# A change to a kernel

A Trainium2 kernel in raw Bass. Each change is traced through the code before it is run; then its result is given, and at the end why.

## The inputs

From the reference program:

~~~python
kernel_name = 'mk_pixart_seq_d2_seqx_r8_2d73e1'
~~~

The reference program's inputs, by name, type and shape:

~~~text
x: float32 [2, 512, 128]
cond_1024: float32 [2, 128]
ctx_1024: float32 [2, 77, 128]
L0_xcond_W_mod: float32 [128, 768]
L0_xcond_b_mod: float32 [768]
L0_xcond_W_qkv: float32 [128, 384]
L0_xcond_b_qkv: float32 [384]
L0_xcond_W_proj: float32 [128, 128]
L0_xcond_b_proj: float32 [128]
L0_xcond_W_qc: float32 [128, 128]
L0_xcond_b_qc: float32 [128]
L0_xcond_W_kvc: float32 [128, 256]
L0_xcond_b_kvc: float32 [256]
L0_xcond_W_cproj: float32 [128, 128]
L0_xcond_b_cproj: float32 [128]
L0_xcond_W_mlp1: float32 [128, 512]
L0_xcond_b_mlp1: float32 [512]
L0_xcond_W_mlp2: float32 [512, 128]
L0_xcond_b_mlp2: float32 [128]
L1_xcond_w_ada: float32 [128, 1152]
L1_xcond_b_ada: float32 [1152]
L1_xcond_w_qkv: float32 [128, 384]
L1_xcond_b_qkv: float32 [384]
L1_xcond_w_so: float32 [128, 128]
L1_xcond_b_so: float32 [128]
L1_xcond_w_q: float32 [128, 128]
L1_xcond_b_q: float32 [128]
L1_xcond_w_kv: float32 [128, 256]
L1_xcond_b_kv: float32 [256]
L1_xcond_w_co: float32 [128, 128]
L1_xcond_b_co: float32 [128]
L1_xcond_w_m1: float32 [128, 1024]
L1_xcond_b_m1: float32 [1024]
L1_xcond_w_m2: float32 [512, 128]
L1_xcond_b_m2: float32 [128]
~~~

## The kernel

This version passes the check below. Parts that the changes do not touch are left out, as marked.

~~~python
from contextlib import ExitStack
import numpy as np
import concourse.bass as bass
from concourse import mybir
ALU = mybir.AluOpType
ACT = mybir.ActivationFunctionType
F32 = mybir.dt.float32
BF16 = mybir.dt.bfloat16
AX_X = mybir.AxisListType.X
B, N, C, S = 2, 512, 128, 77
H, D = 16, 8
P = 128
NT = N // P
SHIFT, WIN = 32, 64
SCALE = float(np.float32(1.0) / np.sqrt(np.float32(D)))
# ... lines 16 to 19 left out
G = 4
NG = H // G
HH = 8
# ... lines 23 to 28 stand in the diff
MODS = (6, 9)
HID = 512
NC_ = HID // P
VECS = {}
# ... lines 33 to 37 left out
    VECS[_name] = _at
    _at += _n
NV = _at
# ... lines 41 to 48 left out
def rooms_in_turns():
    ring = {"M": ["M0", "M1"], "X": ["X0", "X1"], "W": ["W0", "W1"], "Y": ["X0", "X1", "M1"]}
    count, used, turn = {kind: 0 for kind in ring}, {}, {}
    def use(kind, *key):
        if kind in ring:
            room = ring[kind][count[kind] % len(ring[kind])]
            count[kind] += 1
        else:
            room = kind
        turn[key] = (room, used.get(room, 0))
        used[room] = used.get(room, 0) + 1
    use("M", "vecs")
    for n in range(2):
# ... lines 62 to 76 stand in the diff
            use("W", "qkv", layer, b, "v")
        if layer == 0:
            use("M", "ctxT")
# ... lines 80 to 86 stand in the diff
                        use("Y", "max", t, q)
                    if q < 2 and 0 <= t - LOOK < UNITS:
                        use("W", "sT", 0, t - LOOK, q)
# ... lines 90 to 94 left out
                    use("M0", "gates", t)
                if t == 3:
# ... lines 97 to 106 stand in the diff
                if u < B * NT:
                    for half in range(2):
                        use("W", "sT", 1, u, half)
                if 1 <= u <= B * NT:
# ... lines 111 to 122 stand in the diff
            if 1 <= e <= HALVES:
                for part in range(2):
                    use("X", "pT", layer, e - 1, part)
            if e % 2 == 0 and 1 <= e // 2 <= B * NT:
# ... lines 127 to 148 stand in the diff
    with ExitStack() as ctx:
        def sb(name, shape, dt=F32):
# ... lines 151 to 162 left out
        def open_room(pe, *key):
            r, t = TURN[key]
            if t:
                pe.wait_ge(free[r], t)
            return room(*key)
        def filled(ins_, *key):
            ins_.then_inc(full[TURN[key][0]], 1)
        def read_room(eng, *key):
            r, t = TURN[key]
            eng.wait_ge(full[r], t + 1)
            return room(*key)
        def freed(ins_, *key):
            ins_.then_inc(free[TURN[key][0]], 1)
        def wait_full(eng, *key):
            r, t = TURN[key]
            eng.wait_ge(full[r], t + 1)
        def wait_read(eng, *key):
            r, t = TURN[key]
            eng.wait_ge(free[r], t + 1)
# ... lines 182 to 185 left out
        cols = sb("cols", [P, NV])
        cols_dh = sb("cols_dh", [P, NV])
        W = {}
# ... lines 189 to 225 left out
        kcT = sb("kcT", [P, 2, B, S])
        kblk = sb("kblk", [P, B, H, S])
# ... lines 228 to 239 stand in the diff
        mx = sb("mx", [P, 3, G * NT])
        mxw = sb("mxw", [P, B, H, NT])
# ... lines 242 to 244 left out
        pT = big
        pcT = big[0:S, :, :].rearrange("p k (h t) -> p k h t", h=H)
        gT = big[:, :, :].rearrange("p b (c t) -> p b c t", c=NC_)
        rden = sb("rden", [P, 2, SLOTS])
        o = res[:, :, 0, :].rearrange("p b (i c) -> p b i c", c=C)
        oT = res[:, :, 1, :]
        cmax = sb("cmax", [P, 2, HH])
        sc = gates[:, :, :].rearrange("p (k n) c -> p k (n c)", k=2)[:, :, 0:HH * S]
        top = sb("top", [P, 2, HH, 16])
        left = sb("left", [P, 2, HH * S])
# ... lines 255 to 261 stand in the diff
        s_vecs = sem("vecs_loaded")
        s_vecs1 = sem("vecs_of_L1_loaded")
        s_ctx = sem("ctx_loaded")
        s_w = {n: sem(f"loaded_{n}") for n in W}
# ... lines 266 to 287 left out
        s_scr = each("scratch_written")
        s_stack = [each(f"stack_loaded{b}_", NG) for b in range(B)]
# ... lines 290 to 294 left out
        s_top = sem("top_steps")
        s_left = sem("left_ready")
        s_diff = sem("diff_ready")
        s_ex = sem("cross_exp")
        s_pr = sem("cross_weights_ready")
        s_pvd = sem("pv_done")
# ... lines 301 to 328 left out
        def stack_traffic(sp, layer, b):
            sp.wait_ge(s_parts[b], 2 * layer + 2)
            sp.dma_start(scr_q[layer, b].rearrange("(j d) (h t) -> (d h) j t", j=3, h=H),
                         qp[:, b, :, :]).then_inc(s_scr[b], 16)
            for copy in range(3):
                sp.dma_start(scr_k[layer, b, :, copy].rearrange("i d (h t) -> (d h) i t", h=H),
                             kp[:, b, :, :]).then_inc(s_scr[b], 16)
            sp.wait_ge(s_scr[b], 64 * (layer + 1))
            for g in range(NG):
                w = G * N
                rows = scr_q[layer, b][:, g * w:(g + 1) * w]
                sp.dma_start(QS[b][0:ROWS, G * g:G * (g + 1), :],
                             bass.AP(rows.tensor, rows.offset, [[0, 3]] + [list(a) for a in rows.ap])
                             ).then_inc(s_stack[b][g], 16)
                sp.dma_start(KS[b][0:ROWS, G * g:G * (g + 1), :],
                             scr_k[layer, b].rearrange("i j d n -> (i j d) n")[:, g * w:(g + 1) * w]
                             ).then_inc(s_stack[b][g], 16)
        def max_rows(sp, layer, b, h0, nh, k, slot, sem_, done):
            sp.wait_ge(s_ms, done)
            n = nh * NT
            for j in range(3):
# ... lines 350 to 363 stand in the diff
                for stack, row, first, n in ((KS[b], krow, ROWS, 5), (QS[b], qrow, ROWS + 3, 2)):
                    for r in range(n):
# ... lines 366 to 402 left out
        def _(pool):
# ... lines 404 to 422 left out
            def ln_rstd(n, b):
                pool.wait_ge(s_ve[b], n + 1)
                pool.tensor_tensor(rstd[:, b, :], vareps[:, b, :], minus_half[:, 0:NT], ALU.pow).then_inc(s_rstd[b], 1)
            def permute_qk(layer):
                pool.wait_ge(s_w[f"wqkv{layer}"], 16)
                for n in range(2):
                    pool.tensor_copy(wqk[:, layer, n * C:(n + 1) * C].rearrange("p (d h) -> p d h", h=H),
                                     W[f"wqkv{layer}"][:, n * C:(n + 1) * C].rearrange("p (h d) -> p d h", d=D))\
                        .then_inc(s_wqk, 1)
            def split_k(layer, b):
                wait_read(pool, "qkv", layer, b, "k")
                pool.tensor_tensor(res[:, b, 1, :], kf[:, b, :], kp[:, b, 0, :], ALU.subtract).then_inc(s_kres[b], 1)
                pool.wait_ge(s_kmid[b], layer + 1)
                pool.tensor_tensor(kp[:, b, 2, :], res[:, b, 1, :], kp[:, b, 1, :], ALU.subtract)\
                    .then_inc(s_parts[b], 1)
            def gate_outputs():
# ... lines 439 to 457 left out
            def add_bias(n, b):
                pool.wait_ge(s_gw[n], gw_done(n))
                pool.wait_ge(s_hat[b], n + 1)
                pool.tensor_tensor(x[:, b, :, :], x[:, b, :, :],
                                   gb[:, n, b, :].unsqueeze(1).broadcast_to([P, NT, C]), ALU.add)\
                    .then_inc(s_xb[b], 1)
            def ctx_blocks(layer):
                pool.wait_ge(s_const, 4)
                wait_read(pool, "kc", layer)
                if layer:
                    wait_read(pool, "out", 1, B - 1)
                for b in range(B):
                    pool.tensor_tensor(kblk[:, b, :, :], kcT[:, layer, b, :].unsqueeze(1).broadcast_to([P, H, S]),
                                       mask16[:, :].unsqueeze(2).broadcast_to([P, H, S]), ALU.mult)\
                        .then_inc(s_kblk, 1)
            pool.wait_ge(s_mh, 1)
            for b in range(B):
                ln_rstd(0, b)
# ... lines 476 to 519 stand in the diff
            wait_read(act, "vecs")
            act.activation(half_tanh[:, :], cols[:, VECS["cond"]:NV], ACT.Tanh, scale=0.5).then_inc(s_ht, 1)
            def ln_out(n, b):
                ps = read_room(act, "lnT", n, b)
                if n == 1:
                    ins_ = act.activation(hT[:, b, :], ps, ACT.Copy)
                else:
                    layer, k = n // 3, n % 3
                    shift = (0, 3)[k // 2] if layer == 0 else 3 * k
                    if k == 0:
# ... lines 530 to 536 stand in the diff
                act.activation(kf[:, b, :], ps, ACT.Identity, bias=cols_dh[:, c:c + 1])
                if layer:
                    act.wait_ge(s_scr[b], 64)
                freed(act.activation(kp[:, b, 0, :], ps, ACT.Identity, bias=cols_dh[:, c:c + 1]), "qkv", layer, b, "k")
# ... lines 541 to 552 stand in the diff
                if n >= 2:
                    wait_full(act, kind + "T", layer, n - 2)
                freed(act.activation(oraw[:, n % 2, :], ps, ACT.Copy), kind, layer, n)
            def oT_out(m, b):
                ps = read_room(act, "oT", m, b)
                ins_ = act.activation(oT[:, b, :], ps, ACT.Copy)
                freed(ins_, "oT", m, b)
# ... lines 560 to 569 stand in the diff
                    for n in range(3):
                        ps = read_room(act, "wide", n)
# ... lines 572 to 582 left out
                    for n in range(3):
                        ps = read_room(act, "gates", n)
                        k = min(4, len(GATES) * B - 4 * n)
                        freed(act.activation(gates[:, 4 * n:4 * n + k, :],
# ... lines 587 to 606 stand in the diff
                        wait_read(act, "sc", 0, e)
                        if e >= 2:
                            wait_full(act, "pT", 0, e - 2, 1)
                        act.activation(pr[:, k, :], sc[:, k, :], ACT.Exp).then_inc(s_ex, 1)
                    if layer == 1 and e < HALVES:
                        ps = read_room(act, "sc", 1, e)
                        if e >= 2:
                            act.wait_ge(s_diff, e - 1)
# ... lines 615 to 618 left out
                    if layer == 1 and 1 <= e <= HALVES:
                        f, k = e - 1, (e - 1) % 2
                        act.wait_ge(s_diff, f + 1)
                        if f >= 2:
                            wait_full(act, "pT", 1, f - 2, 1)
                        act.activation(pr[:, k, :], diff[:, k, :], ACT.Exp).then_inc(s_ex, 1)
                        act.wait_ge(s_left, f + 1)
                        if f >= 2:
                            act.wait_ge(s_pr, f - 1)
                        act.activation(taken[:, k, :], left[:, k, :], ACT.Exp, scale=-1.0, bias=negbig[:, 0:1])\
                            .then_inc(s_ex, 1)
# ... lines 630 to 651 stand in the diff
                            v = VECS["L0_b_mlp1"] + c
# ... lines 653 to 662 stand in the diff
            state = {"rden": 0, "ms": 0}
            def ln_stats(n, b):
# ... lines 665 to 677 left out
                dve.tensor_scalar(vareps[:, b, :], mv[:, b, :, 1], EPS, None, ALU.add).then_inc(s_ve[b], 1)
            def ln_norm(n, b):
                dve.wait_ge(s_rstd[b], n + 1)
                for i in range(NT):
                    last = dve.tensor_scalar(xhat[:, b, i, :], x[:, b, i, :], mv[:, b, i, 0:1], rstd[:, b, i:i + 1],
                                             ALU.subtract, ALU.mult)
                last.then_inc(s_hat[b], 1)
            def q_out(layer, b):
# ... lines 686 to 699 left out
            def v_out(layer, b):
# ... lines 701 to 704 left out
                for i in range(NT):
                    ins_ = dve.tensor_tensor(V[:, b, i, :, 0:D],
# ... lines 707 to 709 left out
            def split_max(n, rows, key):
# ... lines 711 to 717 left out
                ins_ = dve.scalar_tensor_tensor(out=mres[0:rows, :], in0=ps, scalar=-1.0,
# ... lines 719 to 737 left out
            def residual(n, b):
                ps = read_room(dve, "out", n, b)
                dve.wait_ge(s_xb[b], n + 1)
                ins_ = dve.tensor_tensor(x[:, b, :, :], ps.rearrange("p (i c) -> p i c", c=C), x[:, b, :, :], ALU.add)
                freed(ins_, "out", n, b)
# ... lines 743 to 763 left out
            dve.tensor_scalar(cve[:, :], cmv[:, :, 1], EPS, None, ALU.add).then_inc(s_cst, 1)
            dve.wait_ge(s_vecs, 16 * sum(name[:2] != "L1" for name in VECS))
            dve.wait_ge(s_vecs1, 16 * sum(name[:2] == "L1" for name in VECS))
# ... lines 767 to 774 left out
            dve.scalar_tensor_tensor(out=silu2[:, :], in0=half_tanh[:, :], scalar=1.0, in1=cols[:, VECS["cond"]:NV],
                                     op0=ALU.add, op1=ALU.mult).then_inc(s_sil, 1)
# ... lines 777 to 792 stand in the diff
                        dve.tensor_scalar(chat[:, c, :], ctxt[:, c, :], cmv[:, c, 0:1], crstd[:, c:c + 1],
                                          ALU.subtract, ALU.mult).then_inc(s_chat, 1)
                for b in range(B):
                    v_out(layer, b)
                if layer == 0:
                    for l2 in range(2):
                        ps = read_room(dve, "vc", l2)
                        for b in range(B):
                            ins_ = dve.tensor_tensor(vc[:, l2, b, :, 0:D],
                                                     ps[0:S, b * C:(b + 1) * C].rearrange("p (h d) -> p h d", d=D),
# ... lines 803 to 809 stand in the diff
                        for q in range(NT):
                            if t < HEADS:
                                ps = read_room(dve, "max", t, q)
# ... lines 813 to 818 left out
                        j = t - LOOK - 1
# ... lines 820 to 829 stand in the diff
                                      "maxw", b, i, half)
                        split_max(B * NG + b, H * NT, ("mT", 1, b))
# ... lines 832 to 846 stand in the diff
                        ps = read_room(dve, "sc", 0, e)
                        pv3 = ps.rearrange("p (a n) -> p a n", a=2)[:, :, 0:HH * S // 2]\
# ... lines 849 to 852 left out
                        if e >= 2:
                            dve.wait_ge(s_ex, e - 1)
# ... lines 855 to 858 left out
                    if layer == 1 and e < HALVES:
                        wait_read(dve, "sc", 1, e)
                        if e >= 2:
                            dve.wait_ge(s_ex, HALVES + 2 * (e - 1))
                            dve.wait_ge(s_diff, e - 1)
                        base = 3 * HH * e
                        row = lambda t, h: t[:, k, S * h:S * (h + 1)]
                        for h in range(HH):
                            dve.max(top[:, k, h, 0:8], row(sc, h)).then_inc(s_top, 1)
                        for h in range(HH):
                            dve.wait_ge(s_top, base + h + 1)
                            dve.match_replace(out=row(left, h), in_to_replace=top[:, k, h, 0:8],
                                              in_values=row(sc, h), imm_value=-BIG).then_inc(s_top, 1)
                        for h in range(HH):
                            dve.wait_ge(s_top, base + HH + h + 1)
                            dve.max(top[:, k, h, 8:16], row(left, h)).then_inc(s_top, 1)
                        for h in range(HH):
                            dve.wait_ge(s_top, base + 2 * HH + h + 1)
                            ins_ = dve.match_replace(out=row(left, h), in_to_replace=top[:, k, h, 8:16],
                                                     in_values=row(left, h), imm_value=-BIG)
                        ins_.then_inc(s_left, 1)
                    if e >= 5 and e % 2:
# ... lines 881 to 902 stand in the diff
            def ln_T(n, b):
                ps = open_room(pe, "lnT", n, b)
                pe.wait_ge(s_hat[b], n + 1)
                for i in range(NT):
                    last = pe.transpose(ps[:, i * P:(i + 1) * P], xhat[:, b, i, :], ident[:, :])
                filled(last, "lnT", n, b)
            def qk(layer, b):
                if b == 0:
                    pe.wait_ge(s_w[f"wqkv{layer}"], 16)
                    pe.wait_ge(s_wqk, 2 * (layer + 1))
                wait_read(pe, "lnT", 3 * layer, b)
# ... lines 914 to 924 left out
            def o_turn(m, b, *last_pv):
                ps = open_room(pe, "oT", m, b)
                wait_read(pe, *last_pv)
                for i in range(NT):
                    last = pe.transpose(ps[:, i * P:(i + 1) * P], o[:, b, i, :], ident[:, :])
                filled(last, "oT", m, b)
            def project(n, m, b):
                ps = open_room(pe, "out", n, b)
                wait_read(pe, "oT", m, b)
                pe.wait_ge(s_gw[n], B * ((1 if OUTS[n][3] else 0) + 1))
                if not OUTS[n][3]:
                    pe.wait_ge(s_w[OUTS[n][0]], 16)
                for i in range(NT):
                    last = pe.matmul(ps[:, i * C:(i + 1) * C], oT[:, b, i * P:(i + 1) * P], gw[n, b][:, :],
                                     start=True, stop=True)
                filled(last, "out", n, b)
            def mlp_out(n, b):
                ps = open_room(pe, "out", n, b)
                pe.wait_ge(s_gw[n], B * (NC_ + 1))
                for c in (NC_ - 2, NC_ - 1):
                    wait_read(pe, *(("mlp", 0, b, c) if n == 2 else ("mlpb", b, c)))
                for i in range(NT):
                    for c in range(NC_):
                        last = pe.matmul(ps[:, i * C:(i + 1) * C], gT[:, b, c, i * P:(i + 1) * P],
                                         gw[n, b][:, c * C:(c + 1) * C], start=(c == 0), stop=(c == NC_ - 1))
                filled(last, "out", n, b)
# ... lines 951 to 993 left out
            def sT_L0(j, half):
                n, kt = divmod(j, NT)
# ... lines 996 to 1005 left out
            def pv_L0(j):
                n, kt = divmod(j, NT)
# ... lines 1008 to 1042 left out
            def cross_turn(layer, e):
                pe.wait_ge(*((s_ex, e + 1) if layer == 0 else (s_pr, e + 1)))
# ... lines 1045 to 1050 left out
            def cross_pv(layer, s):
                b, i = steps[s]
                if s == 0:
                    wait_read(pe, "vc", layer)
                ps = open_room(pe, "pvc", layer, s)
                for h in range(H):
# ... lines 1057 to 1074 stand in the diff
                    v(layer, b)
                if layer == 0:
                    ps = open_room(pe, "ctxT")
# ... lines 1078 to 1083 left out
                    for l2 in range(2):
                        w = W[f"wkv{l2}"]
                        ps = open_room(pe, "kc", l2)
                        pe.wait_ge(s_w[f"wkv{l2}"], 16)
                        filled(pe.matmul(ps[:, 0:B * S], w[:, 0:C], ctxT[:, l2, :], start=True, stop=True), "kc", l2)
                        ps = open_room(pe, "vc", l2)
                        for b in range(B):
# ... lines 1091 to 1097 stand in the diff
                                max_L0(t, q)
                            if q < 2 and 0 <= t - LOOK < UNITS:
# ... lines 1100 to 1106 left out
                            gate_rows(t)
                        if t == 3:
# ... lines 1109 to 1120 stand in the diff
                                    for w in range(2):
                                        t0 = i * P + w * WIN
# ... lines 1123 to 1128 left out
                    for u in range(B * NT + 2):
# ... lines 1130 to 1141 left out
                        if 1 <= u <= B * NT:
# ... lines 1143 to 1146 left out
                            for half in range(2):
                                wait_read(pe, "sT", 1, u - 1, half)
# ... lines 1149 to 1167 stand in the diff
                    if 1 <= e <= HALVES:
                        cross_turn(layer, e - 1)
                    if e % 2 == 0 and 1 <= e // 2 <= B * NT:
# ... lines 1171 to 1199 stand in the diff
        "L0_xcond_W_mlp1", "L0_xcond_b_mlp1", "L0_xcond_W_mlp2", "L0_xcond_b_mlp2",
        "L1_xcond_w_ada", "L1_xcond_b_ada", "L1_xcond_w_qkv", "L1_xcond_b_qkv", "L1_xcond_w_so", "L1_xcond_b_so",
# ... lines 1202 to 1218 left out
~~~

## The check

Each version is built for the chip and then run in the instruction-level simulator with its race detector on. The run must end, and the outputs must be finite and agree with the reference within bounds. A version can fail by a data race, a semaphore race, a deadlock, NaN or inf, wrong values, a read of memory that it has not written, or a refusal by the build. The simulator fills memory that was never written with NaN and refuses most reads of bytes that still belong to an earlier tile.

## Change 1, to the kernel above

~~~diff
--- before.py
+++ after.py
@@ -23,6 +23,9 @@
 HEADS = B * H
 UNITS = B * NG * NT
 LOOK = G + 3
+STEPS = HEADS + LOOK + 2
+T_OUT = UNITS // B + LOOK + 2
+U_OUT = NT + 1
 HALVES = B * NT * 2
 QUAD = 32
 SLOTS, DV = 16, D + 1
@@ -62,15 +65,14 @@
         use("W", "wide", n)
     use("M", "mods", 0)
     for layer in range(2):
-        if layer == 0:
-            for b in range(B):
+        for b in range(B):
+            if layer == 0:
                 use("M", "lnT", 0, b)
         for b in range(B):
+            if layer == 1 and b == 1:
+                use("W", "lnT", 3, 1)
             use("M", "qkv", layer, b, "q")
             use("X", "qkv", layer, b, "k")
-            if layer == 1 and b == 0:
-                use("M", "out", 2, 1)
-                use("W", "lnT", 3, 1)
         if layer == 0:
             use("W", "wide", 2)
         for b in range(B):
@@ -80,7 +82,7 @@
             for l2 in range(2):
                 use("M", "kc", l2)
                 use("M", "vc", l2)
-            for t in range(HEADS + LOOK + 2):
+            for t in range(STEPS):
                 j = t - LOOK - 1
                 for q in range(NT):
                     if t < HEADS:
@@ -97,10 +99,14 @@
                     use("M0", "mods", 1)
                 if j > 0 and j % NT == 0:
                     use("Y", "pvT", 0, j // NT - 1)
+                for at, key in ((T_OUT, ("oT", 0, 0)), (T_OUT + 2, ("out", 0, 0)),
+                                (T_OUT + 5, ("lnT", 1, 0)), (T_OUT + 7, ("qc", 0, 0))):
+                    if t == at:
+                        use("Y", *key)
         else:
             for b in range(B):
-                for i in range(NT):
-                    for half in range(2):
+                for half in range(2):
+                    for i in range(NT):
                         use("X", "maxw", b, i, half)
                 use("M1", "mT", 1, b)
             for u in range(B * NT + 2):
@@ -111,12 +117,10 @@
                     use("M0", "pv", 1, u - 1)
                 if u >= 2:
                     use("M1", "pvT", 1, u - 2)
-        for b in range(B):
-            use("M", "oT", 2 * layer, b)
-            use("M", "out", 3 * layer, b)
-        for b in range(B):
-            use("M", "lnT", 3 * layer + 1, b)
-            use("M", "qc", layer, b)
+                for at, key in ((U_OUT, ("oT", 2, 0)), (U_OUT + 1, ("out", 3, 0)),
+                                (U_OUT + 3, ("lnT", 4, 0)), (U_OUT + 4, ("qc", 1, 0))):
+                    if u == at:
+                        use("X", *key)
         for e in range(-1, HALVES + 3):
             if e + 1 < HALVES:
                 use("W", "sc", layer, e + 1)
@@ -127,22 +131,28 @@
                 use("M0", "pvc", layer, e // 2 - 1)
             if e % 2 == 0 and e >= 4:
                 use("M1", "pvcT", layer, e // 2 - 2)
-        for b in range(B):
-            use("M", "oT", 2 * layer + 1, b)
-            use("M", "out", 3 * layer + 1, b)
-        for b in range(B):
-            use("M", "lnT", 3 * layer + 2, b)
-        for b in range(B):
-            for c in range(NC_):
-                if b == 1 and c == 2:
-                    use("M", "out", 3 * layer + 2, 0)
-                use("X", "mlp", layer, b, c)
-                if layer == 1:
-                    use("W", "mlpb", b, c)
+            for at, key in ((-1, ("oT", 2 * layer, 1)), (1, ("out", 3 * layer, 1)),
+                            (3, ("lnT", 3 * layer + 1, 1)), (5, ("qc", layer, 1)),
+                            (11, ("oT", 2 * layer + 1, 0)), (13, ("out", 3 * layer + 1, 0)),
+                            (15, ("lnT", 3 * layer + 2, 0))):
+                if e == at:
+                    use("M1", *key)
+            if e > HALVES:
+                for c in (0, 1) if e == HALVES + 1 else (2, 3):
+                    use("X", "mlp", layer, 0, c)
+                    if layer == 1:
+                        use("W", "mlpb", 0, c)
+        use("M", "oT", 2 * layer + 1, 1)
+        use("M", "out", 3 * layer + 1, 1)
+        use("M", "out", 3 * layer + 2, 0)
+        use("M", "lnT", 3 * layer + 2, 1)
+        for c in range(NC_):
+            use("X", "mlp", layer, 1, c)
+            if layer == 1:
+                use("W", "mlpb", 1, c)
         if layer == 0:
             use("W", "lnT", 3, 0)
-        else:
-            use("M", "out", 5, 1)
+        use("M", "out", 3 * layer + 2, 1)
     return turn
 TURN = rooms_in_turns()
 def build(nc, ins, out):
@@ -228,12 +238,13 @@
         vc = sb("vc", [S, 2, B, H, DV])
         xhat = sb("xhat", [P, B, NT, C])
         hT = sb("hT", [P, B, N])
-        oraw = hT
         qf = sb("qf", [P, B, N])
         kf = xhat[:, :, :, :].rearrange("p b i c -> p b (i c)")
         res = sb("res", [P, B, 2, N])
         qp = sb("qp", [P, B, 3, N], BF16)
         kp = sb("kp", [P, B, 3, N], BF16)
+        oraw = qp[:, :, :, :].rearrange("p b j t -> p (b j t)").bitcast(F32)[:, 0:2 * N]\
+            .rearrange("p (k t) -> p k t", k=2)
         QS = [sb(f"QS{b}", [ROWS + 5, H, N], BF16) for b in range(B)]
         KS = [sb(f"KS{b}", [ROWS + 5, H, N], BF16) for b in range(B)]
         V = sb("V", [P, B, NT, H, DV])
@@ -255,7 +266,7 @@
         diff = early1[:, :].rearrange("p (k n) -> p k n", k=2)
         pr = sb("pr", [P, 2, HH * S])
         taken = early0[:, :].rearrange("p (k n) -> p k n", k=2)
-        sa = qf
+        sa = [[qf[:, b, :], kf[:, b, :]] for b in range(B)]
         scr_q = nc.dram_tensor("scr_q", [2, B, 3 * D, H * N], BF16, kind="Internal").ap()
         scr_k = nc.dram_tensor("scr_k", [2, B, 3, 3, D, H * N], BF16, kind="Internal").ap()
         s_x = each("x_loaded")
@@ -350,14 +361,11 @@
                 sp.dma_start(QS[b][ROWS + j:ROWS + j + 1, h0:h0 + nh, :].rearrange("j h (i t) -> j (h i) t", t=P),
                              mparts[0:n, slot, j, :]).then_inc(sem_, 16)
         def pv_done(eng, k):
-            if k < UNITS:
-                n, kt = divmod(k, NT)
-                if kt == NT - 1:
-                    wait_full(eng, "pv", 0, n)
-                else:
-                    eng.wait_ge(s_pvd, n * (NT - 1) + kt + 1)
+            n, kt = divmod(k, NT)
+            if kt == NT - 1:
+                wait_full(eng, "pv", 0, n)
             else:
-                wait_full(eng, "pv", 1, k - UNITS)
+                eng.wait_ge(s_pvd, n * (NT - 1) + kt + 1)
         def constant_rows(sp):
             sp.wait_ge(s_const, 10)
             for b in range(B):
@@ -476,44 +484,46 @@
             pool.wait_ge(s_cst, 2 * B + 1)
             pool.tensor_tensor(crstd[:, :], cve[:, :], minus_half[0:S, 0:B], ALU.pow).then_inc(s_crs, 1)
             permute_qk(0)
-            for layer in range(2):
-                if layer == 1:
-                    for b in range(B):
-                        ln_rstd(3, b)
+            for b in range(B):
+                split_k(0, b)
+            ctx_blocks(0)
+            permute_qk(1)
+            gate_outputs()
+            for b in range(B):
+                add_bias(0, b)
+            for n in (1, 2):
                 for b in range(B):
-                    split_k(layer, b)
-                    if layer == 1 and b == 0:
-                        add_bias(3, 0)
-                if layer == 0:
-                    ctx_blocks(0)
-                    permute_qk(1)
-                    gate_outputs()
-                    add_bias(0, 0)
-                    add_bias(0, 1)
-                else:
-                    add_bias(3, 1)
-                    ctx_blocks(1)
-                for b in range(B):
-                    ln_rstd(3 * layer + 1, b)
-                for b in range(B):
-                    add_bias(3 * layer + 1, b)
-                if layer == 1:
-                    for e in range(HALVES):
-                        k = e % 2
-                        wait_read(pool, "sc", 1, e)
-                        pool.wait_ge(s_top, 3 * HH * e + HH)
-                        if e >= 2:
-                            pool.wait_ge(s_ex, HALVES + 2 * (e - 1))
-                        pool.tensor_tensor(diff[:, k, :].rearrange("p (h s) -> p h s", s=S),
-                                           sc[:, k, :].rearrange("p (h s) -> p h s", s=S),
-                                           top[:, k, :, 0:1].broadcast_to([P, HH, S]), ALU.subtract)\
-                            .then_inc(s_diff, 1)
-                        pool.wait_ge(s_ex, HALVES + 2 * (e + 1))
-                        pool.tensor_tensor(pr[:, k, :], pr[:, k, :], taken[:, k, :], ALU.mult).then_inc(s_pr, 1)
-                for b in range(B):
-                    ln_rstd(3 * layer + 2, b)
-                for b in range(B):
-                    add_bias(3 * layer + 2, b)
+                    ln_rstd(n, b)
+                    add_bias(n, b)
+            for b in range(B):
+                ln_rstd(3, b)
+            for b in range(B):
+                split_k(1, b)
+            for b in range(B):
+                add_bias(3, b)
+            ctx_blocks(1)
+            ln_rstd(4, 0)
+            add_bias(4, 0)
+            for e in range(HALVES):
+                k = e % 2
+                wait_read(pool, "sc", 1, e)
+                pool.wait_ge(s_top, 3 * HH * e + HH)
+                if e >= 2:
+                    pool.wait_ge(s_ex, HALVES + 2 * (e - 1))
+                pool.tensor_tensor(diff[:, k, :].rearrange("p (h s) -> p h s", s=S),
+                                   sc[:, k, :].rearrange("p (h s) -> p h s", s=S),
+                                   top[:, k, :, 0:1].broadcast_to([P, HH, S]), ALU.subtract).then_inc(s_diff, 1)
+                pool.wait_ge(s_ex, HALVES + 2 * (e + 1))
+                pool.tensor_tensor(pr[:, k, :], pr[:, k, :], taken[:, k, :], ALU.mult).then_inc(s_pr, 1)
+                if e == 1:
+                    ln_rstd(4, 1)
+                if e == 3:
+                    add_bias(4, 1)
+                if e == 14:
+                    ln_rstd(5, 0)
+            add_bias(5, 0)
+            ln_rstd(5, 1)
+            add_bias(5, 1)
         @block.scalar
         def _(act):
             load_vecs(act, s_vecs, "cond", *(name for name in VECS if name[:2] == "L0"))
@@ -530,7 +540,7 @@
                         act.wait_ge(s_mod, layer + 1)
                     ins_ = act.activation(hT[:, b, :], ps, ACT.Identity, scale=mod[layer][:, shift + 1, b:b + 1],
                                           bias=mod[layer][:, shift, b:b + 1])
-                return ins_
+                freed(ins_, "lnT", n, b)
             def k_out(layer, b):
                 ps = read_room(act, "qkv", layer, b, "k")
                 c = VECS["L0_b_qkv" if layer == 0 else "L1_b_qkv"] + 1
@@ -541,12 +551,14 @@
             def k_mid(layer, b):
                 act.wait_ge(s_kres[b], layer + 1)
                 act.activation(kp[:, b, 1, :], res[:, b, 1, :], ACT.Copy).then_inc(s_kmid[b], 1)
-            def exp_sT(k, layer, u):
-                if k >= 2:
-                    pv_done(act, k - 2)
+            def exp_sT(layer, u):
+                if layer == 0 and u >= 2:
+                    pv_done(act, u - 2)
+                if layer == 1 and u:
+                    wait_full(act, "pv", 1, u - 1)
                 for half in range(2):
                     ps = read_room(act, "sT", layer, u, half)
-                    freed(act.activation(pT[:, k % 2, 1024 * half:1024 * (half + 1)], ps, ACT.Exp),
+                    freed(act.activation(pT[:, 0 if layer else u % 2, 1024 * half:1024 * (half + 1)], ps, ACT.Exp),
                           "sT", layer, u, half)
             def pv_out(kind, layer, n):
                 ps = read_room(act, kind, layer, n)
@@ -560,10 +572,10 @@
             for layer in range(2):
                 if layer == 0:
                     for b in range(B):
-                        freed(ln_out(0, b), "lnT", 0, b)
+                        ln_out(0, b)
                 for b in range(B):
                     if layer == 1:
-                        freed(ln_out(3, b), "lnT", 3, b)
+                        ln_out(3, b)
                     k_out(layer, b)
                     k_mid(layer, b)
                 if layer == 0:
@@ -587,20 +599,26 @@
                                              ps[:, 0:k * C].rearrange("p (k c) -> p k c", c=C), ACT.Copy), "gates", n)
                 if layer == 0:
                     for j in range(UNITS):
-                        exp_sT(j, 0, j)
+                        exp_sT(0, j)
                         if j and j % NT == 0:
+                            if j == NT:
+                                for b in range(B):
+                                    act.wait_ge(s_scr[b], 64)
                             pv_out("pv", 0, j // NT - 1)
+                        if j == T_OUT + 1 - LOOK:
+                            oT_out(0, 0)
+                        if j == T_OUT + 6 - LOOK:
+                            ln_out(1, 0)
                     pv_out("pv", 0, B * NG - 1)
                 else:
-                    for u in range(B * NT):
-                        exp_sT(UNITS + u, 1, u)
-                        if u:
+                    for u in range(B * NT + 2):
+                        if u < B * NT:
+                            exp_sT(1, u)
+                        if u == U_OUT + 1:
+                            oT_out(2, 0)
+                        if 1 <= u <= B * NT:
                             pv_out("pv", 1, u - 1)
-                    pv_out("pv", 1, B * NT - 1)
-                for b in range(B):
-                    oT_out(2 * layer, b)
-                for b in range(B):
-                    freed(ln_out(3 * layer + 1, b), "lnT", 3 * layer + 1, b)
+                    ln_out(4, 0)
                 for e in range(HALVES + 4):
                     k = e % 2
                     if layer == 0 and e < HALVES:
@@ -630,22 +648,30 @@
                     f = e - 1 - layer
                     if 0 <= f < HALVES:
                         s = f // 2
-                        if s >= 2 and f % 2 == 0:
-                            wait_full(act, "pvc", layer, s - 2)
+                        slots = 1 if layer else 2
+                        if s >= slots and f % 2 == 0:
+                            wait_full(act, "pvc", layer, s - slots)
                         for part in range(2):
                             ps = read_room(act, "pT", layer, f, part)
                             h0 = HH * (f % 2) + 4 * part
-                            freed(act.activation(pcT[:, s % 2, h0:h0 + 4, :],
+                            freed(act.activation(pcT[:, 1 if layer else s % 2, h0:h0 + 4, :],
                                                  ps[0:S, :].rearrange("p (h t) -> p h t", t=P), ACT.Copy),
                                   "pT", layer, f, part)
                     f = e - 3 - layer
                     if f >= 0 and f % 2 == 0 and f // 2 < B * NT:
                         pv_out("pvc", layer, f // 2)
+                    if e == 0:
+                        oT_out(2 * layer, 1)
+                    if e == 4:
+                        ln_out(3 * layer + 1, 1)
+                    if e == 12:
+                        oT_out(2 * layer + 1, 0)
+                    if e == 16:
+                        ln_out(3 * layer + 2, 0)
                 for b in range(B):
-                    oT_out(2 * layer + 1, b)
-                for b in range(B):
-                    freed(ln_out(3 * layer + 2, b), "lnT", 3 * layer + 2, b)
-                for b in range(B):
+                    if b:
+                        oT_out(2 * layer + 1, 1)
+                        ln_out(3 * layer + 2, 1)
                     for c in range(NC_):
                         ps = read_room(act, "mlp", layer, b, c)
                         if layer == 0:
@@ -653,10 +679,9 @@
                             ins_ = act.activation(gT[:, b, c, :], ps, ACT.Gelu_apprx_tanh, bias=cols[:, v:v + 1])
                         else:
                             v = VECS["L1_b_m1"] + c
-                            k = b * NC_ + c
-                            if k >= 2:
-                                wait_read(act, "mlpb", *divmod(k - 2, NC_))
-                            ins_ = act.activation(sa[:, k % 2, :], ps, ACT.Silu, bias=cols[:, v:v + 1])
+                            if c >= 2:
+                                wait_read(act, "mlpb", b, c - 2)
+                            ins_ = act.activation(sa[b][c % 2], ps, ACT.Silu, bias=cols[:, v:v + 1])
                         freed(ins_, "mlp", layer, b, c)
         @block.vector
         def _(dve):
@@ -777,16 +802,24 @@
             dve.wait_ge(s_sil, 1)
             dve.tensor_scalar(silu_c[:, :], silu2[:, :], 0.5, None, ALU.mult).then_inc(s_sil, 1)
             mod_out(0)
+            def qc_out(layer, b):
+                c = VECS["L0_b_qc" if layer == 0 else "L1_b_q"]
+                ps = read_room(dve, "qc", layer, b)
+                freed(dve.tensor_scalar(qf[:, b, :], ps, cols[:, c:c + 1], SCALE, ALU.add, ALU.mult), "qc", layer, b)
+            def gate_mul(b, c):
+                v = VECS["L1_b_m1"] + NC_ + c
+                ps = read_room(dve, "mlpb", b, c)
+                wait_read(dve, "mlp", 1, b, c)
+                freed(dve.scalar_tensor_tensor(out=gT[:, b, c, :], in0=ps[:, 0:N], scalar=cols[:, v:v + 1],
+                                               in1=sa[b][c % 2], op0=ALU.add, op1=ALU.mult), "mlpb", b, c)
             for layer in range(2):
-                for b in range(B):
-                    if layer:
-                        residual(2, b)
-                        ln_stats(3, b)
-                        ln_norm(3, b)
-                    if b == 0:
-                        continue
-                    q_out(layer, 0)
-                    q_out(layer, 1)
+                if layer:
+                    residual(2, 1)
+                    ln_stats(3, 1)
+                q_out(layer, 0)
+                if layer:
+                    ln_norm(3, 1)
+                q_out(layer, 1)
                 if layer == 0:
                     dve.wait_ge(s_crs, 1)
                     for c in range(B):
@@ -803,7 +836,7 @@
                                                      wide[0:S, BVC[l2], :].rearrange("p (h d) -> p h d", d=D), ALU.add)
                         freed(ins_, "vc", l2)
                 if layer == 0:
-                    for t in range(HEADS + LOOK + 2):
+                    for t in range(STEPS):
                         n, hh = divmod(t, G)
                         if t < HEADS and hh == 0 and n >= 3:
                             wait_full(dve, "mT", 0, n - 3)
@@ -820,10 +853,17 @@
                         if j > 0 and j % NT == 0:
                             b, g = groups[j // NT - 1]
                             divide(("pvT", 0, j // NT - 1), o_view(b, 0, NT, G * g, G), NT, G)
+                        if t == T_OUT + 3:
+                            residual(0, 0)
+                            ln_stats(1, 0)
+                        if t == T_OUT + 4:
+                            ln_norm(1, 0)
+                        if t == T_OUT + 8:
+                            qc_out(0, 0)
                 else:
                     for b in range(B):
-                        for i in range(NT):
-                            for half in range(2):
+                        for half in range(2):
+                            for i in range(NT):
                                 ps = read_room(dve, "maxw", b, i, half)
                                 freed(dve.tensor_reduce(mxw[:, b, HH * half:HH * (half + 1), i],
                                                         ps.rearrange("p (h k) -> p h k", k=WIN), AX_X, ALU.max),
@@ -832,15 +872,12 @@
                     for u in range(B * NT):
                         b, i = steps[u]
                         divide(("pvT", 1, u), o_view(b, i, 1, 0, H), 1, H)
-                for b in range(B):
-                    residual(3 * layer, b)
-                    ln_stats(3 * layer + 1, b)
-                    ln_norm(3 * layer + 1, b)
-                for b in range(B):
-                    c = VECS["L0_b_qc" if layer == 0 else "L1_b_q"]
-                    ps = read_room(dve, "qc", layer, b)
-                    ins_ = dve.tensor_scalar(qf[:, b, :], ps, cols[:, c:c + 1], SCALE, ALU.add, ALU.mult)
-                    freed(ins_, "qc", layer, b)
+                        if u == NT:
+                            residual(3, 0)
+                            ln_stats(4, 0)
+                        if u == NT + 1:
+                            ln_norm(4, 0)
+                    qc_out(1, 0)
                 for e in range(HALVES + 4):
                     k = e % 2
                     if layer == 0 and e < HALVES:
@@ -881,22 +918,31 @@
                         s = (e - 5) // 2
                         b, i = steps[s]
                         divide(("pvcT", layer, s), o_view(b, i, 1, 0, H), 1, H)
-                for b in range(B):
-                    residual(3 * layer + 1, b)
-                    ln_stats(3 * layer + 2, b)
-                    ln_norm(3 * layer + 2, b)
+                    if e == 1:
+                        residual(3 * layer, 1)
+                        ln_stats(3 * layer + 1, 1)
+                    if e == 2:
+                        ln_norm(3 * layer + 1, 1)
+                    if e == 6:
+                        qc_out(layer, 1)
+                    if e == 14:
+                        residual(3 * layer + 1, 0)
+                        ln_stats(3 * layer + 2, 0)
+                    if e == 15:
+                        ln_norm(3 * layer + 2, 0)
                 if layer == 1:
-                    for b in range(B):
-                        for c in range(NC_):
-                            if b == 1 and c == 3:
-                                residual(5, 0)
-                            k = b * NC_ + c
-                            v = VECS["L1_b_m1"] + NC_ + c
-                            ps = read_room(dve, "mlpb", b, c)
-                            wait_read(dve, "mlp", 1, b, c)
-                            ins_ = dve.scalar_tensor_tensor(out=gT[:, b, c, :], in0=ps[:, 0:N], scalar=cols[:, v:v + 1],
-                                                            in1=sa[:, k % 2, :], op0=ALU.add, op1=ALU.mult)
-                            freed(ins_, "mlpb", b, c)
+                    for c in range(NC_):
+                        gate_mul(0, c)
+                residual(3 * layer + 1, 1)
+                ln_stats(3 * layer + 2, 1)
+                ln_norm(3 * layer + 2, 1)
+                residual(3 * layer + 2, 0)
+                if layer == 0:
+                    ln_stats(3, 0)
+                    ln_norm(3, 0)
+                else:
+                    for c in range(NC_):
+                        gate_mul(1, c)
                     residual(5, 1)
         @block.tensor
         def _(pe):
@@ -1057,18 +1103,34 @@
                     if h % 4 == 0:
                         wait_read(pe, "pT", layer, 2 * s + h // HH, h // 4 % 2)
                     q, c = h % G * QUAD, h // G
-                    last = pe.matmul(ps[q:q + DV, c * P:(c + 1) * P], vc[:, layer, b, h, :], pcT[:, s % 2, h, :],
+                    last = pe.matmul(ps[q:q + DV, c * P:(c + 1) * P], vc[:, layer, b, h, :], pcT[:, 1 if layer else s % 2, h, :],
                                      start=True, stop=True)
                 filled(last, "pvc", layer, s)
+            def qc(layer, b):
+                ps = open_room(pe, "qc", layer, b)
+                pe.wait_ge(s_w[f"wqc{layer}"], 16)
+                wait_read(pe, "lnT", 3 * layer + 1, b)
+                filled(pe.matmul(ps, W[f"wqc{layer}"][:, :], hT[:, b, :], start=True, stop=True), "qc", layer, b)
+            def mlp_in(layer, b, c):
+                name = "wmlp1" if layer == 0 else "wm1"
+                w = W[name]
+                pe.wait_ge(s_w[name], 16)
+                wait_read(pe, "lnT", 3 * layer + 2, b)
+                ps = open_room(pe, "mlp", layer, b, c)
+                filled(pe.matmul(ps, w[:, c * P:(c + 1) * P], hT[:, b, :], start=True, stop=True),
+                       "mlp", layer, b, c)
+                if layer == 1:
+                    ps = open_room(pe, "mlpb", b, c)
+                    filled(pe.matmul(ps, w[:, HID + c * P:HID + (c + 1) * P], hT[:, b, :],
+                                     start=True, stop=True), "mlpb", b, c)
             for layer in range(2):
                 if layer == 0:
                     for b in range(B):
                         ln_T(0, b)
                 for b in range(B):
+                    if layer == 1 and b == 1:
+                        ln_T(3, 1)
                     qk(layer, b)
-                    if layer == 1 and b == 0:
-                        mlp_out(2, 1)
-                        ln_T(3, 1)
                 if layer == 0:
                     wide_rows(2)
                 for b in range(B):
@@ -1091,7 +1153,7 @@
                             last = pe.matmul(ps[0:S, b * C:(b + 1) * C], ctxT[:, l2, b * S:(b + 1) * S], w[:, C:2 * C],
                                              start=True, stop=True)
                         filled(last, "vc", l2)
-                    for t in range(HEADS + LOOK + 2):
+                    for t in range(STEPS):
                         j = t - LOOK - 1
                         for q in range(NT):
                             if t < HEADS:
@@ -1109,12 +1171,20 @@
                             mod_columns(1)
                         if j > 0 and j % NT == 0:
                             pv_turn("pv", 0, j // NT - 1)
+                        if t == T_OUT:
+                            o_turn(0, 0, "pvT", 0, NG - 1)
+                        if t == T_OUT + 2:
+                            project(0, 0, 0)
+                        if t == T_OUT + 5:
+                            ln_T(1, 0)
+                        if t == T_OUT + 7:
+                            qc(0, 0)
                 else:
                     for b in range(B):
-                        for g in range(NG):
-                            pe.wait_ge(s_stack[b][g], 64)
-                        for i in range(NT):
-                            for half in range(2):
+                        for half in range(2):
+                            for g in range(2 * half, 2 * half + 2):
+                                pe.wait_ge(s_stack[b][g], 64)
+                            for i in range(NT):
                                 ps = open_room(pe, "maxw", b, i, half)
                                 for hb in range(HH):
                                     h = HH * half + hb
@@ -1149,19 +1219,18 @@
                             for h in range(H):
                                 q, c = h % G * QUAD, h // G
                                 last = pe.matmul(ps[q:q + DV, c * P:(c + 1) * P], V[:, b, i, h, :],
-                                                 pT[:, (UNITS + u - 1) % 2, h * P:(h + 1) * P], start=True, stop=True)
+                                                 pT[:, 0, h * P:(h + 1) * P], start=True, stop=True)
                             filled(last, "pv", 1, u - 1)
                         if u >= 2:
                             pv_turn("pv", 1, u - 2)
-                for b in range(B):
-                    o_turn(2 * layer, b, "pvT", layer, (b + 1) * (NG if layer == 0 else NT) - 1)
-                    project(3 * layer, 2 * layer, b)
-                for b in range(B):
-                    ln_T(3 * layer + 1, b)
-                    ps = open_room(pe, "qc", layer, b)
-                    pe.wait_ge(s_w[f"wqc{layer}"], 16)
-                    wait_read(pe, "lnT", 3 * layer + 1, b)
-                    filled(pe.matmul(ps, W[f"wqc{layer}"][:, :], hT[:, b, :], start=True, stop=True), "qc", layer, b)
+                        if u == U_OUT:
+                            o_turn(2, 0, "pvT", 1, NT - 1)
+                        if u == U_OUT + 1:
+                            project(3, 2, 0)
+                        if u == U_OUT + 3:
+                            ln_T(4, 0)
+                        if u == U_OUT + 4:
+                            qc(1, 0)
                 for e in range(-1, HALVES + 3):
                     if e + 1 < HALVES:
                         cross_scores(layer, e + 1)
@@ -1171,29 +1240,32 @@
                         cross_pv(layer, e // 2 - 1)
                     if e % 2 == 0 and e >= 4:
                         pv_turn("pvc", layer, e // 2 - 2)
-                for b in range(B):
-                    o_turn(2 * layer + 1, b, "pvcT", layer, NT * b + NT - 1)
-                    project(3 * layer + 1, 2 * layer + 1, b)
-                for b in range(B):
-                    ln_T(3 * layer + 2, b)
-                w = W["wmlp1" if layer == 0 else "wm1"]
-                pe.wait_ge(s_w["wmlp1" if layer == 0 else "wm1"], 16)
-                for b in range(B):
-                    wait_read(pe, "lnT", 3 * layer + 2, b)
-                    for c in range(NC_):
-                        if b == 1 and c == 2:
-                            mlp_out(3 * layer + 2, 0)
-                        ps = open_room(pe, "mlp", layer, b, c)
-                        filled(pe.matmul(ps, w[:, c * P:(c + 1) * P], hT[:, b, :], start=True, stop=True),
-                               "mlp", layer, b, c)
-                        if layer == 1:
-                            ps = open_room(pe, "mlpb", b, c)
-                            filled(pe.matmul(ps[:, 0:N], w[:, HID + c * P:HID + (c + 1) * P], hT[:, b, :],
-                                             start=True, stop=True), "mlpb", b, c)
+                    if e == -1:
+                        o_turn(2 * layer, 1, "pvT", layer, B * (NG if layer == 0 else NT) - 1)
+                    if e == 1:
+                        project(3 * layer, 2 * layer, 1)
+                    if e == 3:
+                        ln_T(3 * layer + 1, 1)
+                    if e == 5:
+                        qc(layer, 1)
+                    if e == 11:
+                        o_turn(2 * layer + 1, 0, "pvcT", layer, NT - 1)
+                    if e == 13:
+                        project(3 * layer + 1, 2 * layer + 1, 0)
+                    if e == 15:
+                        ln_T(3 * layer + 2, 0)
+                    if e > HALVES:
+                        for c in (0, 1) if e == HALVES + 1 else (2, 3):
+                            mlp_in(layer, 0, c)
+                o_turn(2 * layer + 1, 1, "pvcT", layer, B * NT - 1)
+                project(3 * layer + 1, 2 * layer + 1, 1)
+                mlp_out(3 * layer + 2, 0)
+                ln_T(3 * layer + 2, 1)
+                for c in range(NC_):
+                    mlp_in(layer, 1, c)
                 if layer == 0:
                     ln_T(3, 0)
-                else:
-                    mlp_out(5, 1)
+                mlp_out(3 * layer + 2, 1)
 _INS = ["x", "cond_1024", "ctx_1024",
         "L0_xcond_W_mod", "L0_xcond_b_mod", "L0_xcond_W_qkv", "L0_xcond_b_qkv", "L0_xcond_W_proj", "L0_xcond_b_proj",
         "L0_xcond_W_qc", "L0_xcond_b_qc", "L0_xcond_W_kvc", "L0_xcond_b_kvc", "L0_xcond_W_cproj", "L0_xcond_b_cproj",
~~~

### Trace

1. Hunks in diff order.
 - Constants: STEPS = 32+7+2 = 41, T_OUT = 32//2+7+2 = 25, U_OUT = 5.
 - Room table: `lnT 3,1` moves. `oT`, `out`, `lnT`, `qc` of b=0 enter the t loop through ring Y (X0, X1, M1) and the u loop through ring X. The b=1 turns and the second outputs enter the e loop on M1. The MLP of b=0 follows at e=17 and 18. maxw loops swap.
 - `oraw` moves from hT to the bytes of qp. `sa` becomes qf/kf per b.
 - `pv_done` shrinks.
 - Pool: one straight list of rstd, split_k, add_bias.
 - ACT: `ln_out` frees its own room. Layer 1 uses pT slot 0 and pcT slot 1. New calls sit at given j, u, e.
 - DVE: `qc_out` and `gate_mul` are new. Residual, stats and norm sit inside the t, u and e loops.
 - PE: `qc` and `mlp_in` are new, turns are placed in the loops, and the `[:, 0:N]` on the mlpb output is gone.

2. oraw on qp. qp holds 2*3*512 bf16 = 6144 B per partition and oraw takes 4096 B, that is b=0 and j=0 of b=1. Can layer 0 write while DMAs still read qp? Before the first `pv_out`, ACT does `act.wait_ge(s_scr[b], 64)` for both b. One q copy and three k copies give 4*16 = 64, all of layer 0's scratch DMAs, so the reads are over. In layer 1, PE waits for `s_stack[b][g]` at 64 for both b before the u loop. SP issues those loads after `s_scr[b]` reaches 128, so the chain reaches ACT through `sT`. The next q_out on DVE follows the last `divide` of pvcT, which waits for the transposes that read oraw. Closed.

3. big, hT and kf. Layer 0's gT[:, 0] could meet pcT slot 0. Its last reader is cross_pv s=6 at e=14, and mlp 0,0,0 is filled at e=17, later on the same PE; matmuls complete in program order. Layer 1's `gate_mul(0, c)` writes slot 0 while pcT is slot 1. sa[b][1] is xhat[:, b], whose transposes precede the `lnT` read that gates the MLP. No overlap.

4. Pool order. `ln_rstd(3, 1)` stands before `split_k(1, 0)`. It needs `residual(2, 1)`, which needs mlp_out(2,1) on PE, issued before layer 1's qk. Nothing there waits on split_k. ACT's `k_mid(1, 0)` waits until Pool arrives, and Pool can arrive. Closed.

5. Layer 1 u loop. PE at u=5 issues pvT 3, then oT. ACT at u=6 runs exp_sT, needing pv 5, which PE fills at u=6 before `project`; then oT_out. DVE takes residual(3,0) after divide 4. PE at u=8 runs ln_T(4,0), and at u=9 qc waits for ACT's ln_out after its loop. ACT's last pv_out is 7, with its pvT predecessor already issued. This runs through.

6. mlpb operand. `pe.matmul(ps, w[:, HID + c * P...], hT[:, b, :])` replaces `ps[:, 0:N]`, while DVE keeps `ps[:, 0:N]`. mlpb sits in a W room, which also holds `sT` halves of 1024 columns. Does `room("mlpb", ...)` return 512 or 1024 columns? The definition of `room` is left out. The `lnT 3,*` turns also use W and are read whole into 512 columns, so some keys are cut. This stays open.

7. Layer 0 t loop, oT(0,0) at t=25. It takes ring Y position p at the end of t=25. At t=26 max q0 takes p+1, q1 takes p+2, q2 takes p again. `open_room` waits for ACT's oT_out, at j=19, after exp_sT(0, 19). The sT halves for j=19 are issued at t=26 with q=0 and q=1, before q=2 blocks. exp_sT(19) also needs pv of unit 17, whose step is t=25 (j = t-8). The printed lines let this through.

8. out(0,0) at t=27. `project(0, 0, 0)` runs at the end of PE's t=27 (T_OUT+2) and fills a Y room c. Its only free is `freed(ins_, "out", n, b)` in `residual(0, 0)`, which DVE calls at `t == T_OUT + 3`, t=28, after that trip's q loop.
 PE at t=28 is below HEADS = 32, so it opens four max rooms: q0 on c+1, q1 on c+2, q2 on c+3, which is c in a ring of three. `pe.wait_ge(free[r], t)` then needs the free of out(0,0).
 DVE at t=28 first runs `for q in range(NT): if t < HEADS: ps = read_room(dve, "max", t, q)`. It reads q0 and q1, then waits at q2 for a matmul that PE has not issued.
 PE waits for DVE's residual, and DVE waits for PE's max(28,2).

9. Could left-out lines move this? Any further Y use in that trip only brings room c round sooner. PE must pass three Y opens before it fills max(28,3), and DVE must read max(28,3) before the residual. DVE's own left-out lines could not call `residual(0, 0)` earlier without repeating the printed call. pvT escapes, since DVE divides it at the end of the same trip that PE fills it. The cycle holds on every schedule.

10. Remaining placements. lnT(1,0) at t=30 is freed by ACT at j=24, whose sT comes at t=31 with q0 and q1, before q2 needs the room: no cycle. qc(0,0) at t=32 is past the last max. In the e loop, PE, ACT and DVE calls sit in matching trips, with sc, pT and pvc on rooms other than M1.

11. Ranking. The certain fault is the wait cycle at t=28 in layer 0: PE at max(28,2) against DVE before residual(0,0). The mlpb width of step 6 would be met earlier, at the build, but rests on an unseen helper. The forecast is that the kernel stops with PE and DVE waiting on each other.

Verdict before the run: it deadlocks (chance of passing: 4 in 100).

### Result

The version deadlocked.

~~~text
DeadlockException: Deadlock detected!
simulate(): machine quiescent with 6 timeline(s) still parked — deadlock:
  Core 0: ACT waits for PE, PE waits for ACT.
  Core 0: ACT is stuck at I-650 (EventSemaphore, just before kernel.py:561): pv_done (Sem191) is 15 and must be >= 16. PE I-3837 (Matmult, kernel.py:1061) would add 1, but comes 7 instructions after I-3827, where PE is stuck; 8 more instructions would add to it.
  Core 0: PE is stuck at I-3827 (EventSemaphore, just before kernel.py:1076): free_X0 (Sem106) is 42 and must be >= 43. ACT I-668 (Activation, kernel.py:535) would add 1, but comes 11 instructions after I-650, where ACT is stuck; 59 more instructions would add to it.
  Core 0: PL is stuck at I-321 (TensorTensor, kernel.py:433): ln_var_eps0 (Sem155) is 1 and must be >= 2. DVE I-1672 (TensorScalarPtr, kernel.py:703) would add 1, but comes 20 instructions after I-1641, where DVE is stuck; 4 more instructions would add to it.
  Core 0: SP is stuck at I-143 (DMACopy, kernel.py:361): max_split_steps (Sem179) is 18 and must be >= 21. DVE I-1642 (TensorScalarPtr, kernel.py:741) would add 1, but comes 1 instruction after I-1641, where DVE is stuck; 11 more instructions would add to it.
  Core 0: DVE is stuck at I-1641 (EventSemaphore, just before kernel.py:741): full_X0 (Sem100) is 43 and must be >= 44. PE I-3828 (Matmult, kernel.py:1076) would add 1, but comes 1 instruction after I-3827, where PE is stuck; 58 more instructions would add to it.
~~~

## Trying a fix

Step 8's cycle: out(0,0) likely holds X0; PE needs free_X0 43, DVE needs full_X0 44 before `residual(0, 0)`. Line 1076 is likely mT(0,6). Draining out at T_OUT + 2 cures it. Likewise lnT(1,0) blocks max(31,2), while ACT's pv_out at j=24 needs unit 23.

~~~diff
--- before.py
+++ after.py
@@ -608,5 +608,5 @@
                         if j == T_OUT + 1 - LOOK:
                             oT_out(0, 0)
-                        if j == T_OUT + 6 - LOOK:
+                        if j == T_OUT + 5 - LOOK:
                             ln_out(1, 0)
                     pv_out("pv", 0, B * NG - 1)
@@ -854,5 +854,5 @@
                             b, g = groups[j // NT - 1]
                             divide(("pvT", 0, j // NT - 1), o_view(b, 0, NT, G * g, G), NT, G)
-                        if t == T_OUT + 3:
+                        if t == T_OUT + 2:
                             residual(0, 0)
                             ln_stats(1, 0)
~~~

DVE drains out(0,0) at the end of t=27, waiting only for that trip's project, whose oT is read at j=19. ACT reads lnT(1,0) at j=23; its sT was issued at t=30, and pv_out at j=24 no longer stands before it. No count, room order or space changes. The u and e loops trace through on printed lines. The remaining risk is an overlap or race in later code that the deadlock hid. Chance of passing: 80 in 100.

The patched version passed the check.

The pass confirms the two moves together; neither hunk ran alone, and the patched version was not run on a chip. The patch cures the wait cycle: DVE runs `residual(0, 0)` before it reads the maxima of t=28. "waiting only for that trip's project" is false, since `residual` also has `dve.wait_ge(s_xb[b], n + 1)`. The places of mT and of unit 23 within a trip were guesses at left-out lines.

## Why change 1 failed

The deciding rule comes from the code: `open_room` waits for the release of the room's previous turn, so that release must not need anything PE issues after the reopening. Ring Y has three rooms. Before the change, its printed users were the maxima and pvT, which DVE drains in the trip that fills them, and the `oT` and `out` turns stood after the loop in ring M. With the change, the release of out(0,0) in `residual(0, 0)` stands behind DVE's reads of t=28, and PE cannot fill all of those before it reopens the room.

The message pairs PE with ACT because it names ACT I-668 as one instruction that would add to `free_X0`. Line 535 is the copy in `ln_out` for n == 1, so that release belongs to lnT(1,0). PE fills that turn only at t=30, while the `pv_done` count of 16 that ACT waits for is unit 20, of PE's t=28. The release that PE lacks is therefore an earlier one, and it fits out(0,0), which DVE frees.

The first hunk rests on the same rule with ACT as the releasing engine: a release placed behind `pv_out` inherits what `pv_out` waits for. That this was a second deadlock is likely, but no run showed it alone.

A chip would hang too, since these are the kernel's own semaphore waits.

The trace in hindsight. The forecast of the trace was right; step 8 decided it.
- Step 8, "then waits at q2": the message puts DVE in a wait at line 741, likely inside `split_max`, so the third Y turn is likely mT. Step 11's "max(28,2)" repeats this. Step 9 had allowed for unseen Y turns.
- Step 10, "no cycle": at j=24 `pv_out("pv", 0, j // NT - 1)` comes before `ln_out(1, 0)` and needs unit 23, issued in PE's t=31. In that same trip the third Y open needs lnT's room. If unit 23 follows that open, as is likely, this is a second deadlock (not run alone). The patched version calls `ln_out` at j=23.
- Step 6 rested on the unseen `room`; the build accepted the operand.

To carry over. When a turn of another kind joins a shared room ring, count the opens until its room returns. Check that the releasing engine reaches its release without first needing anything the opening engine issues after that reopen, including calls placed just before the release in the same trip.
